# A change to a kernel

A Trainium2 kernel in Tile for eight cores. Each change is traced through the code before it is run; then its result is given, and at the end why.

## The inputs

From the reference program:

~~~python
kernel_name = 'mk_sandwich_d1_jaxref_r8_e93ccf'
~~~

The reference program's inputs, by name, type and shape, before any split over the cores:

~~~text
L0_attn_hidden_states: bfloat16 [2, 2048, 128]
L0_attn_q_w: bfloat16 [128, 128]
L0_attn_q_b: bfloat16 [128]
L0_attn_k_w: bfloat16 [128, 128]
L0_attn_k_b: bfloat16 [128]
L0_attn_v_w: bfloat16 [128, 128]
L0_attn_v_b: bfloat16 [128]
L0_attn_o_w: bfloat16 [128, 128]
L0_attn_o_b: bfloat16 [128]
L0_ffn_Wqkv: bfloat16 [6, 128, 3072]
L0_ffn_q_scale: bfloat16 [6, 64]
L0_ffn_k_scale: bfloat16 [6, 64]
L0_ffn_Wo: bfloat16 [6, 1024, 128]
L0_ffn_ln_g: bfloat16 [6, 128]
L0_ffn_ln_b: bfloat16 [6, 128]
L0_ffn_W1: bfloat16 [6, 128, 682]
L0_ffn_b1: bfloat16 [6, 682]
L0_ffn_W2: bfloat16 [6, 341, 128]
L0_ffn_b2: bfloat16 [6, 128]
~~~

## The kernel

This version passes the check below.

~~~python
import numpy as np
import ml_dtypes
import concourse.bass as bass
from contextlib import ExitStack
from concourse import mybir
from concourse.ap import AP
F32 = mybir.dt.float32
BF = mybir.dt.bfloat16
AF = mybir.ActivationFunctionType
OP = mybir.AluOpType
AX = mybir.AxisListType
NT = 768
NA = 832
DEPTH = 6
SPACE = 17.0
SYNC = mybir.DependencyInfo(mybir.DependencyClass.Sync, mybir.DependencyReason.DATA)
NEG = -30000.0
def input_shard_spec():
    return {}
def _bf(a):
    return np.ascontiguousarray(a).astype(ml_dtypes.bfloat16)
def _rot_tables():
    half = np.arange(0, 64, 2, dtype=np.float64)
    inv_freq = 1.0 / 10000.0 ** (half / 64)
    base = (half + 0.4 * 64) / (1.4 * 64)
    def mat(pos, sign):
        fr = pos * inv_freq
        sc = base ** (sign * pos / 16.0)
        c = np.cos(fr) * sc
        s = np.sin(fr) * sc
        m = np.zeros((128, 128))
        for h in range(2):
            o = 64 * h
            for d in range(32):
                m[o + d, o + d] = c[d]
                m[o + d + 32, o + d + 32] = c[d]
                m[o + d + 32, o + d] = -s[d]
                m[o + d, o + d + 32] = s[d]
        return m
    tq = np.stack([mat(p, 1.0) for p in range(64)], axis=1)
    tk = np.stack([mat(p, -1.0) for p in range(-32, 64)], axis=1)
    return _bf(tq), _bf(tk)
def _consts():
    kk = np.arange(128)[:, None]
    r64 = np.arange(64)[None, :]
    mA = np.where((kk >= r64) & (kk <= r64 + 64), 0.0, NEG)
    kb = (np.arange(128) % 64)[:, None]
    r32 = np.arange(32)[None, :]
    mB = np.where((kb >= r32) & (kb <= r32 + 32), 0.0, NEG)
    maskA = np.tile(mA, (1, 8))
    maskB = np.tile(mB, (1, 16))
    ident = np.eye(128)
    onesm = np.full((128, 128), 1.0 / 128)
    hm = np.zeros((128, 16))
    for h in range(16):
        hm[8 * h : 8 * h + 8, h] = 1.0
    return _bf(np.concatenate([maskA, maskB, ident, onesm, hm], axis=1))
def _valids():
    v = np.ones((8, 128, 32), np.float32)
    for c in range(8):
        vl = 0.0 if c % 4 == 0 else 1.0
        vr = 0.0 if c % 4 == 3 else 1.0
        v[c, :, 0] = vl
        v[c, :, 1] = vr
        for m in range(12):
            for p in range(128):
                a = 64 * m + p
                v[c, p, 2 + m] = vl if a < 288 else (vr if a >= 800 else 1.0)
        for f in range(1, 12):
            for p in range(128):
                s = 64 * f - 32 + 32 * (p // 64) + (p % 64)
                v[c, p, 14 + f] = vl if s < 256 else 1.0
    return v
def kernel(tc, ins, outs):
    nc = tc.nc
    out = outs[0]
    tq_np, tk_np = _rot_tables()
    c_np = _consts()
    d_tq = nc.inline_tensor(tq_np, name="rot_q")
    d_tk = nc.inline_tensor(tk_np, name="rot_k")
    d_c = nc.inline_tensor(c_np, name="cst_bf")
    d_v = nc.inline_tensor(_valids(), name="cst_valid")
    d_id = nc.inline_tensor(np.eye(128).astype(np.float32), name="cst_idf")
    x_flat = ins["L0_attn_hidden_states"][:, :, :].flatten_outer_dims()
    pid = nc.partition_id()
    own = pid * 512
    left = ((pid + 7) % 8) * 512
    right = ((pid + 1) % 8) * 512
    with ExitStack() as es:
        cp = es.enter_context(tc.tile_pool(name="cst", bufs=1))
        lw = es.enter_context(tc.tile_pool(name="lw", bufs=2))
        wp = es.enter_context(tc.tile_pool(name="work", bufs=2))
        pq = es.enter_context(tc.tile_pool(name="psQ", bufs=2, space=bass.MemoryType.PSUM))
        pr = es.enter_context(tc.tile_pool(name="psR", bufs=2, space=bass.MemoryType.PSUM))
        po = es.enter_context(tc.tile_pool(name="psO", bufs=2, space=bass.MemoryType.PSUM))
        pm = es.enter_context(tc.tile_pool(name="psM", bufs=2, space=bass.MemoryType.PSUM))
        dp = es.enter_context(tc.tile_pool(name="dram", bufs=3, space=bass.MemoryType.DRAM))
        nc.scalar.preload_act_table_set("natural_log_exp_and_others")
        lwA = lw.tile([128, 3072], BF, tag="wqkv", name="lwA")
        hT = lwA[:, 0:NA]
        QT = lwA[:, NA : 2 * NA]
        KT = lwA[:, 2 * NA : 3 * NA]
        waT = lwA[:, 3 * NA : 3 * NA + 512].rearrange("p (a b) -> p a b", b=128)
        xa = lw.tile([128, 7, 128], BF, tag="wo", name="xa")
        xr = cp.tile([128, 6, 128], BF, name="xr")
        vt = cp.tile([128, 32], F32, name="vt")
        cb = cp.tile([128, 512 + 512 + 128 + 128 + 16], BF, name="cb")
        idf = cp.tile([128, 128], F32, name="idf")
        wa = wp.tile([128, 4, 128], BF, tag="ge", name="wa")
        vob = cp.tile([128, 2, 128], BF, name="vob")
        pr1 = cp.tile([32, 128], BF, name="pr1")
        pr2 = cp.tile([36, 128], BF, name="pr2")
        qkb = cp.tile([128, 2, DEPTH, 64], BF, name="qkb")
        tq = cp.tile([128, 64, 128], BF, name="tq")
        tk = cp.tile([128, 96, 128], BF, name="tk")
        chunks = [(0, 128), (128, 128), (256, 85), (341, 128), (469, 128), (597, 85)]
        nc.gpsimd.memset(pr2[:], 0.0)
        nc.sync.dma_start(out=xa[:, 0:2, :], in_=x_flat[bass.ds(left + 224, 256), :].rearrange("(i p) d -> p i d", p=128))
        nc.sync.dma_start(out=xa[0:32, 2, :], in_=x_flat[bass.ds(left + 480, 32), :])
        nc.sync.dma_start(out=xa[32:128, 2, :], in_=x_flat[bass.ds(own, 96), :])
        nc.sync.dma_start(out=xa[:, 3:6, :], in_=x_flat[bass.ds(own + 96, 384), :].rearrange("(i p) d -> p i d", p=128))
        nc.sync.dma_start(out=xa[0:32, 6, :], in_=x_flat[bass.ds(own + 480, 32), :])
        nc.sync.dma_start(out=xa[32:64, 6, :], in_=x_flat[bass.ds(right, 32), :])
        nc.scalar.dma_start(out=cb[:], in_=d_c[:, :])
        for i, k in enumerate(("q_w", "k_w", "v_w", "o_w")):
            nc.scalar.dma_start(out=wa[:, i, :], in_=ins["L0_attn_" + k][:, :])
        nc.scalar.dma_start(out=vt[:], in_=d_v[bass.ds(pid, 1), :, :].rearrange("o p f -> (o p) f"))
        r = 30
        for k in ("q_b", "k_b"):
            nc.gpsimd.dma_start(out=pr1[r : r + 1, :], in_=ins["L0_attn_" + k][:].unsqueeze(0))
            r += 1
        for i, k in enumerate(("v_b", "o_b")):
            nc.gpsimd.dma_start(out=vob[:, i, :], in_=ins["L0_attn_" + k][:].unsqueeze(0).broadcast_to([128, 128]))
        r = 0
        for k in ("ln_g", "ln_b", "b2"):
            nc.sync.dma_start(out=pr1[r : r + 6, :], in_=ins["L0_ffn_" + k][:, :])
            r += 6
        for k in ("q_scale", "k_scale"):
            for h in range(2):
                nc.sync.dma_start(out=pr1[r : r + 6, 64 * h : 64 * h + 64], in_=ins["L0_ffn_" + k][:, :])
            r += 6
        nc.sync.dma_start(out=xr[:, 0:2, :], in_=x_flat[bass.ds(left + 256, 256), :].rearrange("(i p) d -> p i d", p=128))
        nc.sync.dma_start(out=xr[:, 2:6, :], in_=x_flat[bass.ds(own, 512), :].rearrange("(i p) d -> p i d", p=128))
        nc.sync.dma_start(out=idf[:], in_=d_id[:, :])
        for i, k in enumerate(("q_scale", "k_scale")):
            nc.sync.dma_start(
                out=qkb[:, i, :, :].rearrange("p l d -> p (l d)"),
                in_=ins["L0_ffn_" + k][:, :].rearrange("l d -> (l d)").unsqueeze(0).broadcast_to([128, 384]),
            )
        for i, (c0, cn) in enumerate(chunks):
            nc.sync.dma_start(out=pr2[6 * i : 6 * i + 6, 0:cn], in_=ins["L0_ffn_b1"][:, c0 : c0 + cn])
        maskA = cb[:, 0:512]
        maskB = cb[:, 512:1024]
        ident = cb[:, 1024:1152]
        onesm = cb[:, 1152:1280]
        hm = cb[:, 1280:1296]
        wqkv, wo, w1, w2 = [], [], [], []
        def load_weights(l):
            eng = nc.gpsimd if l else nc.sync
            t = lw.tile([128, 3072], BF, tag="wqkv", name=f"wqkv{l}")
            eng.dma_start(out=t[:], in_=ins["L0_ffn_Wqkv"][l, :, :])
            wqkv.append(t)
            t = lw.tile([128, 8, 128], BF, tag="wo", name=f"wo{l}")
            eng.dma_start(out=t[:], in_=ins["L0_ffn_Wo"][l, :, :].rearrange("(c p) o -> p c o", p=128))
            wo.append(t)
            t = lw.tile([128, 682], BF, tag="w1", name=f"w1{l}")
            eng.dma_start(out=t[:], in_=ins["L0_ffn_W1"][l, :, :])
            w1.append(t)
            t = lw.tile([128, 3, 128], BF, tag="w2", name=f"w2{l}")
            eng.dma_start(out=t[:, 0:2, :], in_=ins["L0_ffn_W2"][l, 0:256, :].rearrange("(c p) o -> p c o", p=128))
            eng.dma_start(out=t[0:85, 2, :], in_=ins["L0_ffn_W2"][l, 256:341, :])
            w2.append(t)
        eps5 = cp.tile([128, 1], F32, name="eps5")
        nc.vector.memset(eps5[:], 1e-5)
        mvA = wp.tile([128, 7, 2], F32, name="mvA", bufs=1)
        rsA = wp.tile([128, 7], F32, name="rsA", bufs=1)
        nc.vector.memset(mvA[:], 1.0)
        for i in range(7):
            n = 128 if i < 6 else 64
            st = wp.tile([128, 6], F32, tag="bst", name="bst", bufs=4)
            nc.vector.bn_stats(st[0:n], xa[0:n, i, :])
            nc.vector.bn_aggr(mvA[0:n, i, :], st[0:n])
        nc.scalar.activation(rsA[:], mvA[:, :, 1], AF.Ln, bias=eps5[:, 0:1])
        nc.scalar.activation(rsA[:], rsA[:], AF.Exp, scale=-0.5)
        for i in range(7):
            n = 128 if i < 6 else 64
            h = wp.tile([128, 128], BF, tag="onA", name="h")
            nc.vector.tensor_scalar(h[0:n, :], xa[0:n, i, :], mvA[0:n, i, 0:1], rsA[0:n, i : i + 1], OP.subtract, OP.mult)
            tp = pq.tile([128, 1024], BF, tag="q", name="tp")
            nc.tensor.transpose(tp[:, 0:n], h[0:n, :], ident[0:n, 0:n])
            nc.scalar.copy(hT[:, 128 * i : 128 * i + n], tp[:, 0:n])
        tpw = pr.tile([128, 1024], BF, tag="r", name="tpw")
        for i in range(4):
            nc.tensor.transpose(tpw[:, 128 * i : 128 * i + 128], wa[:, i, :], ident)
        nc.vector.tensor_copy(lwA[:, 3 * NA : 3 * NA + 512], tpw[:, 0:512])
        pr1x = cp.tile([32, 128], BF, name="pr1x")
        nc.vector.tensor_copy(pr1x[:], pr1[:])
        tp1 = pm.tile([128, 1024], BF, tag="m", name="tp1")
        nc.tensor.transpose(tp1[:, 0:32], pr1x[:], ident[0:32, 0:32])
        par1 = cp.tile([128, 32], F32, name="par1")
        nc.vector.tensor_copy(par1[:], tp1[:, 0:32])
        for j in range(2):
            sl = slice(416 * j, 416 * j + 416)
            pj = pr.tile([128, 512], F32, tag="r", name="pj")
            nc.tensor.matmul(pj[:, 0:416], waT[:, 0, :], hT[:, sl])
            nc.vector.tensor_scalar(QT[:, sl], pj[:, 0:416], par1[:, 30:31], 1.0 / np.sqrt(8.0), OP.add, OP.mult)
            pk = po.tile([128, 512], F32, tag="o", name="pk")
            nc.tensor.matmul(pk[:, 0:416], waT[:, 1, :], hT[:, sl])
            nc.scalar.activation(KT[:, sl], pk[:, 0:416], AF.Identity, bias=par1[:, 31:32])
        nc.vector.tensor_scalar(KT[:, 0:288], KT[:, 0:288], vt[:, 0:1], None, OP.mult)
        nc.vector.tensor_scalar(KT[:, 800:832], KT[:, 800:832], vt[:, 1:2], None, OP.mult)
        nc.gpsimd.tensor_copy(tk[:, 0, 0:1], hT[:, 0:1])
        nc.gpsimd.tensor_copy(tq[:, 0, 0:1], hT[:, 0:1])
        load_weights(0)
        nc.sync.dma_start(out=tk[:], in_=d_tk[:, :, :])
        nc.sync.dma_start(out=tq[:], in_=d_tq[:, :, :])
        def late_params():
            pr2x = wp.tile([36, 128], BF, tag="onA", name="pr2x")
            nc.vector.tensor_copy(pr2x[:], pr2[:])
            nc.tensor.transpose(tp1[:, 64:100], pr2x[:], ident[0:36, 0:36])
            nc.vector.tensor_copy(par2[:], tp1[:, 64:100])
            nc.vector.tensor_copy(lnb_bf[:], par1[:, 6:12])
            nc.vector.tensor_tensor(qk_t[:], par1[:, 18:30], par1[:, 18:30], OP.mult)
            nc.vector.tensor_scalar(qk_t[:], qk_t[:], 1e-12, 2e-6, OP.is_lt, OP.mult)
            nc.vector.tensor_tensor(qk_fix[:], par1[:, 18:30], qk_t[:], OP.add)
            nc.vector.tensor_tensor(qk_t[:], qk_fix[:], qk_fix[:], OP.mult)
            nc.vector.reciprocal(iqk2[:], qk_t[:])
            nc.gpsimd.memset(wss[:], 0.0)
            for i in range(4):
                for h in range(2):
                    nc.gpsimd.tensor_copy(wss[64 * h : 64 * h + 64, :, i, 4 * h + i], iqk2[64 * h : 64 * h + 64, 6 * (i // 2) : 6 * (i // 2) + 6])
            qkt = wp.tile([128, 768], BF, tag="ge", name="qkt")
            qkf = qkb[:].rearrange("p a l d -> p (a l d)")
            nc.gpsimd.tensor_tensor(qkt[:], qkf, qkf, OP.mult)
            nc.gpsimd.tensor_scalar(qkt[:], qkt[:], 1e-12, 2e-6, OP.is_lt, OP.mult)
            nc.gpsimd.tensor_tensor(qkf, qkf, qkt[:], OP.add)
        par2 = cp.tile([128, 36], F32, name="par2")
        lnb_bf = cp.tile([128, 6], BF, name="lnb_bf")
        qk_fix = cp.tile([128, 12], F32, name="qk_fix")
        qk_t = cp.tile([128, 12], F32, name="qk_t")
        iqk2 = cp.tile([128, 12], F32, name="iqk2")
        wss = cp.tile([128, DEPTH, 4, 32], BF, name="wss")
        def ln_tok(src, dst, n):
            st = wp.tile([128, 6], F32, tag="bst", name="bst", bufs=4)
            mv = wp.tile([128, 2], F32, tag="bmv", name="bmv", bufs=4)
            nc.vector.bn_stats(st[0:n], src)
            nc.vector.bn_aggr(mv[0:n], st[0:n])
            rs = wp.tile([128, 1], F32, tag="rs", name="rs", bufs=4)
            nc.scalar.activation(rs[0:n], mv[0:n, 1:2], AF.Ln, bias=eps5[0:n, 0:1])
            nc.scalar.activation(rs[0:n], rs[0:n], AF.Exp, scale=-0.5)
            nc.vector.tensor_scalar(dst, src, mv[0:n, 0:1], rs[0:n, 0:1], OP.subtract, OP.mult)
        x1 = cp.tile([128, 6, 128], F32, name="x1")
        zT = cp.tile([128, NT], F32, name="zT")
        xsA = cp.tile([128, NT + 1], BF, name="xs0")
        nc.gpsimd.memset(xsA[64:128, 0:1], 0.0)
        def skew(dst, src, a, b):
            nc.gpsimd.tensor_copy(dst[0:64, a:b], src[0:64, a:b])
            nc.gpsimd.tensor_copy(dst[64:128, a + 1 : b + 1], src[64:128, a:b])
            if a < 256 <= b:
                nc.vector.tensor_scalar(dst[64:128, 256:257], dst[64:128, 256:257], vt[64:128, 0:1], None, OP.mult)
        def tile_a(t):
            oA = po.tile([128, 16, 9], F32, tag="o", name="oA")
            for u in range(2):
                m = 2 * t + u
                QX = wp.tile([128, 16, 64], BF, tag="on", name="QX")
                (nc.vector if u else nc.gpsimd).tensor_tensor(
                    QX[:],
                    QT[:, 32 + 64 * m : 96 + 64 * m].unsqueeze(1).broadcast_to([128, 16, 64]),
                    hm.unsqueeze(2).broadcast_to([128, 16, 64]),
                    OP.mult,
                )
                pv = pq.tile([128, 512], F32, tag="q", name="pv")
                nc.tensor.matmul(pv[:, 0:128], hT[:, 64 * m : 64 * m + 128], waT[:, 2, :])
                va = wp.tile([128, 16, 9], BF, tag="va", name="va", bufs=3)
                nc.gpsimd.memset(va[:, :, 8:9], 1.0)
                nc.vector.tensor_tensor(
                    va[:, :, 0:8], pv[:, 0:128].rearrange("p (h d) -> p h d", d=8), vob[:, 0, :].rearrange("p (h d) -> p h d", d=8), OP.add
                )
                if m < 5 or m == 11:
                    nc.vector.tensor_scalar(va[:, :, 0:8], va[:, :, 0:8], vt[:, 2 + m : 3 + m], None, OP.mult)
                yield 0.7
                pT = wp.tile([128, 16, 64], BF, tag="pT", name="pTa", bufs=4)
                for k in range(2):
                    s = pr.tile([128, 512], F32, tag="r", name="s")
                    nc.tensor.matmul(s[:], ident, maskA, start=True, stop=False)
                    nc.tensor.matmul(
                        s[:], KT[:, 64 * m : 64 * m + 128], QX[:, 8 * k : 8 * k + 8, :].rearrange("p h q -> p (h q)"), start=False, stop=True
                    )
                    nc.scalar.activation(pT[:, 8 * k : 8 * k + 8, :].rearrange("p h q -> p (h q)"), s[:], AF.Exp)
                yield 1.3
                for h in range(16):
                    nc.tensor.matmul(oA[64 * u : 64 * u + 64, h, :], pT[:, h, :], va[:, h, :], start=(h == 0), stop=(h == 15), skip_group_check=True)
                yield 0.5
            rd = wp.tile([128, 16], F32, tag="rdA", name="rdA")
            nc.vector.reciprocal(rd[:], oA[:, :, 8])
            on = wp.tile([128, 16, 8], BF, tag="onA", name="onA")
            nc.vector.tensor_tensor(on[:], oA[:, :, 0:8], rd[:].unsqueeze(2).broadcast_to([128, 16, 8]), OP.mult)
            yield 1.0
            tp = pm.tile([128, 1024], BF, tag="m", name="tp")
            nc.tensor.transpose(tp[:, 0:128], on[:].rearrange("p h d -> p (h d)"), ident)
            aT = wp.tile([128, 128], BF, tag="aT", name="aT")
            nc.scalar.copy(aT[:], tp[:, 0:128])
            yield 0.7
            py = pm.tile([128, 512], F32, tag="m", name="py")
            nc.tensor.matmul(py[:, 0:128], aT[:], waT[:, 3, :])
            yo = wp.tile([128, 128], F32, tag="yo", name="yo")
            nc.vector.tensor_tensor(yo[:], py[:, 0:128], vob[:, 1, :], OP.add)
            yield 0.7
            yn = wp.tile([128, 128], F32, tag="yn", name="yn")
            ln_tok(yo[:], yn[:], 128)
            nc.vector.tensor_tensor(x1[:, t, :], yn[:], xr[:, t, :], OP.add)
            yield 2.2
            z = wp.tile([128, 128], F32, tag="yo", name="z")
            ln_tok(x1[:, t, :], z[:], 128)
            yield 2.0
            pz = pm.tile([128, 512], F32, tag="m", name="pz")
            nc.tensor.transpose(pz[:, 0:128], z[:], idf[:])
            nc.vector.tensor_copy(zT[:, 128 * t : 128 * t + 128], pz[:, 0:128])
            skew(xsA, zT, 128 * t, 128 * t + 128)
            yield 1.5
        x = zT
        layers = [dict() for _ in range(DEPTH + 1)]
        layers[0]["xs"] = xsA
        starts = [1, 1, 2, 2, 3, 3]
        def layer_prep(l):
            f0 = starts[l]
            for i in (1, 0):
                wv = wqkv[l][:, 1024 * i : 1024 * i + 1024].rearrange("p (h d) -> p h d", d=64)
                nc.gpsimd.tensor_tensor(wv, wv, qkb[:, i, l, :].unsqueeze(1).broadcast_to([128, 16, 64]), OP.mult)
            pb = pm.tile([128, 512], F32, tag="m", name="pb")
            for i, (c0, cn) in enumerate(chunks):
                nc.tensor.matmul(pb[0:cn, i : i + 1], w1[l][:, c0 : c0 + cn], lnb_bf[:, l : l + 1], start=True, stop=True, skip_group_check=True)
            b1e = wp.tile([128, 6], F32, tag="b1e", name="b1e")
            p2v = par2[:].rearrange("p (c l) -> p c l", l=6)
            for cs, cn in ((slice(0, 2), 128), (slice(3, 5), 128), (slice(2, 3), 85), (slice(5, 6), 85)):
                nc.vector.tensor_tensor(b1e[0:cn, cs], pb[0:cn, cs], p2v[0:cn, cs, l], OP.add)
            layers[l]["wqkf"] = wqkv[l]
            layers[l]["b1e"] = b1e
        def layer_tiles(l):
            f0 = starts[l]
            xsF = wp.tile([128, NT + 1], BF, tag="xsF", name="xsF")
            nc.gpsimd.memset(xsF[64:128, 64 * f0 : 64 * f0 + 1], 0.0)
            layers[l]["xsF"] = xsF
            if l < DEPTH - 1:
                xsN = wp.tile([128, NT + 1], BF, tag="xsA", name="xsA")
                nc.gpsimd.memset(xsN[:, 0 : 64 * f0], 0.0)
                nc.gpsimd.memset(xsN[64:128, 64 * f0 : 64 * f0 + 1], 0.0)
                layers[l + 1]["xs"] = xsN
        def block(l, bi, fa, fb):
            if bi == 0:
                layer_tiles(l)
            L = layers[l]
            xsA, xsF, wqkf, b1e = L["xs"], L["xsF"], L["wqkf"], L["b1e"]
            F = fb - fa
            n = 64 * F
            a = 64 * fa
            nk = n + 32
            J = (F + 1) // 2
            u = F / 4.0
            qkx = wp.tile([128, 16, 288], BF, tag="qkx", name="qkx")
            sqs = {}
            for c in (8, 9, 10, 11, 12, 13, 14, 15, 4, 5, 6, 7, 0, 1, 2, 3):
                p = pq.tile([128, 512], F32, tag="q", name="pqk")
                nc.tensor.matmul(p[:, 0:nk], wqkf[:, 128 * c : 128 * c + 128], xsA[:, a - 32 : a + n])
                nc.scalar.copy(qkx[:, c, 0:nk], p[:, 0:nk])
                if c % 4 == 3:
                    i = c // 4
                    sq = wp.tile([128, 4, 288], BF, tag="sq", name="sq", bufs=3)
                    sqs[i] = sq
                    eng = nc.gpsimd if i in (2, 1) else nc.vector
                    eng.tensor_tensor(sq[:, :, 0:nk], qkx[:, 4 * i : 4 * i + 4, 0:nk], qkx[:, 4 * i : 4 * i + 4, 0:nk], OP.mult)
                yield 0.35 * u
            yield 2.0 * u
            ss = pq.tile([128, 512], F32, tag="q", name="ss")
            for k, i in enumerate((2, 3, 1, 0)):
                for g in range(4):
                    nc.tensor.matmul(
                        ss[32 * g : 32 * g + 32, 0:nk], wss[:, l, i, :], sqs[i][:, g, 0:nk], start=(k == 0), stop=(k == 3), tile_position=(0, 32 * g)
                    )
            lns = wp.tile([128, 288], F32, tag="lns", name="lns")
            nc.vector.tensor_scalar(lns[:, 0:nk], ss[:, 0:nk], 1e-24, None, OP.max)
            nc.scalar.activation(lns[:, 0:nk], lns[:, 0:nk], AF.Ln)
            rin = wp.tile([128, 288], BF, tag="rin", name="rin")
            nc.scalar.activation(rin[:, 0:nk], lns[:, 0:nk], AF.Exp, scale=-0.5)
            rd_d = dp.tile([2, 4, 4, 288], BF, tag="rd_d", name="rd_d")
            for g in range(4):
                nc.sync.dma_start(out=rd_d[:, :, g, 0:nk].rearrange("h i n -> (h i) n"), in_=rin[32 * g : 32 * g + 8, 0:nk])
            rb = wp.tile([128, 16, 288], BF, tag="rb", name="rb")
            for i in (1, 0):
                for h in range(2):
                    src = rd_d[h : h + 1, 2 * i : 2 * i + 2, :, 0:nk].rearrange("h i g n -> h (i g) n").broadcast_to([64, 8, nk])
                    nc.sync.dma_start(out=rb[64 * h : 64 * h + 64, 8 * i : 8 * i + 8, 0:nk], in_=src)
            yield 2.0
            v1, v0 = [], []
            if bi == 0:
                vx = wp.tile([32, 16, 65], BF, tag="vx", name="vx", bufs=1)
                for k in range(2):
                    p = pq.tile([128, 512], F32, tag="q", name="pv0")
                    nc.tensor.matmul(p[0:32, :], xsA[:, a - 32 : a], wqkv[l][:, 2048 + 512 * k : 2560 + 512 * k])
                    nc.scalar.activation(vx[:, 8 * k : 8 * k + 8, 0:64], p[0:32].rearrange("p (h d) -> p h d", d=64), AF.Copy, scale=vt[0:32, 0:1])
                nc.vector.tensor_scalar(vx[:, :, 64:65], vt[0:32, 0:1].unsqueeze(1).broadcast_to([32, 16, 1]), 1e-30, None, OP.max)
                prev = vx[:, :, :]
            else:
                prev = L["vprev"]
            for j in range(J):
                tn = min(128, n - 128 * j)
                v = wp.tile([128, 16, 65], BF, tag="v1", name="v1", bufs=5)
                for k in range(2):
                    p = pq.tile([128, 512], F32, tag="q", name="pvv")
                    nc.tensor.matmul(p[0:tn, :], xsA[:, a + 128 * j : a + 128 * j + tn], wqkv[l][:, 2048 + 512 * k : 2560 + 512 * k])
                    pv3 = p[0:tn].rearrange("p (h d) -> p h d", d=64)
                    if fa < 4:
                        nc.scalar.activation(v[0:tn, 8 * k : 8 * k + 8, 0:64], pv3, AF.Copy, scale=vt[0:tn, 0:1])
                    else:
                        nc.scalar.copy(v[0:tn, 8 * k : 8 * k + 8, 0:64], pv3)
                if fa < 4:
                    nc.vector.tensor_scalar(v[0:tn, :, 64:65], vt[0:tn, 0:1].unsqueeze(1).broadcast_to([tn, 16, 1]), 1e-30, None, OP.max)
                else:
                    nc.gpsimd.memset(v[0:tn, :, 64:65], 1.0)
                w = wp.tile([128, 16, 65], BF, tag="v0", name="v0", bufs=4)
                nc.gpsimd.dma_start(out=w[0:32], in_=prev)
                nc.gpsimd.dma_start(out=w[32:tn], in_=v[0 : tn - 32])
                prev = v[tn - 32 : tn, :, :]
                v1.append(v)
                v0.append(w)
                yield 1.2
            L["vprev"] = prev
            yield 2.0
            qo = wp.tile([128, 8, F, 64], BF, tag="qo", name="qo")
            ko = wp.tile([128, 8, F, 96], BF, tag="ko", name="ko")
            per = min(512 // (8 * F), 16)
            for tab, cbase, pos0, cnt, dst in ((tk, 8, -32, 96, ko), (tq, 0, 0, 64, qo)):
                for r0 in range(0, cnt, per):
                    kk = min(per, cnt - r0)
                    p = pr.tile([128, 512], F32, tag="r", name="prot")
                    for r in range(kk):
                        pos = 32 + pos0 + r0 + r
                        nc.tensor.matmul(
                            p[:, 8 * F * r : 8 * F * r + 8 * F].rearrange("p (c f) -> p c f", f=F),
                            tab[:, r0 + r, :],
                            qkx[:, cbase : cbase + 8, pos : pos + 64 * (F - 1) + 1 : 64],
                            start=(r == 0),
                            stop=True,
                            skip_group_check=True,
                        )
                    rv = rb[:, cbase : cbase + 8, 32 + pos0 + r0 : 32 + pos0 + r0 + kk]
                    rv = AP(rv.tensor, rv.offset, [rv.ap[0], rv.ap[1], (64, F), rv.ap[2]])
                    nc.vector.tensor_tensor(
                        dst[:, :, :, r0 : r0 + kk], p[:, 0 : 8 * F * kk].rearrange("p (r c f) -> p c f r", c=8, f=F), rv, OP.mult
                    )
                    yield 0.6 * kk * F / 64.0
            pts = []
            for j in range(J):
                sp = [pr.tile([128, 512], F32, tag="r", name=f"s{e}") for e in range(2)]
                for e in range(2):
                    nc.tensor.matmul(sp[e][:], ident, maskB, start=True, stop=False, skip_group_check=True)
                for c in range(8):
                    for par in range(2):
                        for fi in range(min(2, F - 2 * j)):
                            for e in range(2):
                                nc.tensor.matmul(
                                    sp[e][64 * fi : 64 * fi + 64, 256 * par + 32 * c : 256 * par + 32 * c + 32],
                                    ko[64 * e : 64 * e + 64, c, 2 * j + fi, 32 * par : 32 * par + 64],
                                    qo[64 * e : 64 * e + 64, c, 2 * j + fi, 32 * par : 32 * par + 32],
                                    start=False,
                                    stop=True,
                                    skip_group_check=True,
                                )
                pT = wp.tile([128, 2, 512], BF, tag="pT", name="pT", bufs=4)
                for e in range(2):
                    nc.scalar.activation(pT[:, e, :], sp[e][:], AF.Exp, scale=8.0)
                pts.append(pT)
                yield 1.5
            oT = wp.tile([128, 8, 2, 2, 64], BF, tag="oT", name="oT", bufs=1)
            for fi in range(min(2, F)):
                Jf = (F - fi + 1) // 2
                np_ = 64 * Jf
                on = wp.tile([128, 16, 64], BF, tag="on", name="on")
                for h0, hn in ((0, 7), (7, 7), (14, 2)):
                    o = po.tile([128, 512], F32, tag="o", name="o")
                    ov = o[:, 0 : 65 * hn].rearrange("p (h d) -> p h d", d=65)
                    for hh in range(hn):
                        h = h0 + hh
                        for j in range(Jf):
                            for par in range(2):
                                r = 32 * (2 * j + par)
                                nc.tensor.matmul(
                                    ov[r : r + 32, hh, :],
                                    pts[j][64 * fi : 64 * fi + 64, h % 2, 256 * par + 32 * (h // 2) : 256 * par + 32 * (h // 2) + 32],
                                    (v1 if par else v0)[j][64 * fi : 64 * fi + 64, h, :],
                                    start=(hh == 0),
                                    stop=True,
                                    skip_group_check=True,
                                )
                    rd = wp.tile([128, 8], F32, tag="rd", name="rd", bufs=4)
                    nc.vector.reciprocal(rd[0:np_, 0:hn], ov[0:np_, :, 64])
                    nc.vector.tensor_tensor(
                        on[0:np_, h0 : h0 + hn, :], ov[0:np_, :, 0:64], rd[0:np_, 0:hn].unsqueeze(2).broadcast_to([np_, hn, 64]), OP.mult
                    )
                    yield 0.7
                tp = pm.tile([128, 1024], BF, tag="m", name="tp")
                for c in range(8):
                    nc.tensor.transpose(
                        tp[:, 128 * c : 128 * c + np_], on[0:np_, 2 * c : 2 * c + 2, :].rearrange("p h d -> p (h d)"), ident[0:np_, 0:np_]
                    )
                nc.scalar.copy(
                    oT[:, :, 0:Jf, fi, :],
                    tp[:].rearrange("p (c t) -> p c t", c=8)[:, :, 0:np_].rearrange("p c (j r) -> p c j r", r=64),
                )
                yield 1.0
            py = pm.tile([128, 512], F32, tag="m", name="py")
            for c in range(8):
                nc.tensor.matmul(py[:, 0:n], wo[l][:, c, :], oT[:, c, :, :, :].rearrange("p j f r -> p (j f r)")[:, 0:n], start=(c == 0), stop=(c == 7))
            nc.vector.tensor_tensor(x[:, a : a + n], py[:, 0:n], x[:, a : a + n], OP.add)
            skew(xsF, x, a, a + n)
            yield 2.5
            pmu = pm.tile([128, 512], F32, tag="m", name="pmu")
            nc.tensor.matmul(pmu[:, 0:n], onesm, xsF[:, a : a + n])
            xc = wp.tile([128, 256], BF, tag="xc", name="xc")
            nc.vector.tensor_tensor(xc[:, 0:n], xsF[:, a : a + n], pmu[:, 0:n], OP.subtract)
            x2 = wp.tile([128, 256], BF, tag="x2", name="x2")
            nc.gpsimd.tensor_tensor(x2[:, 0:n], xc[:, 0:n], xc[:, 0:n], OP.mult)
            yield 1.5
            nc.tensor.matmul(pmu[:, 256 : 256 + n], onesm, x2[:, 0:n])
            lv = wp.tile([128, 256], F32, tag="lv", name="lv")
            nc.scalar.activation(lv[:, 0:n], pmu[:, 256 : 256 + n], AF.Ln, bias=eps5[:, 0:1])
            rsd = wp.tile([128, 256], BF, tag="rsd", name="rsd")
            nc.scalar.activation(rsd[:, 0:n], lv[:, 0:n], AF.Exp, scale=-0.5)
            xn = wp.tile([128, 256], BF, tag="xn", name="xn")
            nc.vector.scalar_tensor_tensor(xn[:, 0:n], xc[:, 0:n], par1[:, l : l + 1], rsd[:, 0:n], OP.mult, OP.mult)
            yield 1.5
            hs = wp.tile([128, 3, 256], BF, tag="hs", name="hs")
            pg = po.tile([128, 512], F32, tag="o", name="pg")
            p3 = po.tile([128, 512], F32, tag="o", name="p3")
            pgv = [pg[:, 0:n], pg[:, 256 : 256 + n], p3[:, 0:n]]
            mm = None
            for i in range(3):
                cn = chunks[i][1]
                mm = nc.tensor.matmul(pgv[i][0:cn], w1[l][:, chunks[3 + i][0] : chunks[3 + i][0] + cn], xn[:, 0:n], start=True, stop=True)
            ge = wp.tile([128, 3, 256], BF, tag="ge", name="ge")
            gl = []
            for i in range(3):
                cn = chunks[i][1]
                gl.append(nc.scalar.activation(ge[0:cn, i, 0:n], pgv[i][0:cn], AF.Gelu, bias=b1e[0:cn, 3 + i : 4 + i]))
            for i in range(2):
                tc.add_manual_dep(gl[i].ins, mm.ins.name, SYNC, reason="gelu run")
            with tc.issue_after(gl[2].ins):
                nc.scalar.preload_act_table_set("natural_log_exp_and_others")
            nc.tensor.matmul(p3[0:85, 256 : 256 + n], w1[l][:, 256:341], xn[:, 0:n], start=True, stop=True)
            pa = po.tile([128, 512], F32, tag="o", name="pa")
            pav = [pa[:, 0:n], pa[:, 256 : 256 + n], p3[:, 256 : 256 + n]]
            for i in range(2):
                nc.tensor.matmul(pav[i], w1[l][:, chunks[i][0] : chunks[i][0] + 128], xn[:, 0:n], start=True, stop=True)
            for i in (2, 0, 1):
                cn = chunks[i][1]
                nc.vector.scalar_tensor_tensor(hs[0:cn, i, 0:n], pav[i][0:cn], b1e[0:cn, i : i + 1], ge[0:cn, i, 0:n], OP.add, OP.mult)
            yield 3.0
            p2 = pm.tile([128, 512], F32, tag="m", name="p2")
            for i in range(3):
                cn = chunks[i][1]
                nc.tensor.matmul(p2[:, 0:n], w2[l][0:cn, i, :], hs[0:cn, i, 0:n], start=(i == 0), stop=(i == 2))
            nc.vector.scalar_tensor_tensor(x[:, a : a + n], p2[:, 0:n], par1[:, 12 + l : 13 + l], x[:, a : a + n], OP.add, OP.add)
            if l < DEPTH - 1:
                skew(layers[l + 1]["xs"], x, a, a + n)
            yield 1.0
        mine = cp.tile([128, 4, 128], BF, name="mine")
        def final(t):
            pz = pm.tile([128, 512], F32, tag="m", name="pz")
            nc.tensor.transpose(pz[:, 0:128], x[:, 256 + 128 * t : 384 + 128 * t], idf[:])
            zf = wp.tile([128, 128], F32, tag="yo", name="zf")
            nc.vector.tensor_copy(zf[:], pz[:, 0:128])
            yield 0.5
            zn = wp.tile([128, 128], F32, tag="yn", name="zn")
            ln_tok(zf[:], zn[:], 128)
            nc.vector.tensor_tensor(mine[:, t, :], zn[:], x1[:, 2 + t, :], OP.add)
            yield 1.0
        def prep(l):
            if l == 0:
                late_params()
            else:
                load_weights(l)
            layer_prep(l)
            yield 0.1
        tasks = []
        for t in range(6):
            tasks.append((("A", t), [], 5.0, tile_a, (t,)))
            if t == 0:
                tasks.append((("prep", 0), [], 0.0, prep, (0,)))
            if t % 2 == 1:
                bi = t // 2
                fa, fb = ((1, 4), (4, 8), (8, 12))[bi]
                tasks.append((("B", 0, bi), [("A", t - 1), ("A", t), ("prep", 0)], 0.0, block, (0, bi, fa, fb)))
        for l in range(1, DEPTH):
            fr = [(starts[l], 4), (4, 8), (8, 12)]
            for bi, (fa, fb) in enumerate(fr):
                deps = [("B", l - 1, bi), ("prep", l)] + ([("B", l - 1, bi - 1)] if bi else [])
                tasks.append((("B", l, bi), deps, SPACE * max(0.5, (fb - fa) / 4.0), block, (l, bi, fa, fb)))
        out_tasks = []
        for tk_ in tasks:
            out_tasks.append(tk_)
            if tk_[0][0] == "B" and tk_[0][2] == 2 and tk_[0][1] < DEPTH - 1:
                l = tk_[0][1]
                pre = [("B", l - 1, 2)] if l else [("A", 5)]
                out_tasks.append((("prep", l + 1), pre, 0.0, prep, (l + 1,)))
        for t in range(4):
            out_tasks.append((("F", t), [("B", DEPTH - 1, 1 + t // 2)], 0.0, final, (t,)))
        done_at = {}
        live = []
        ready_t = 0.0
        nxt = 0
        while nxt < len(out_tasks) or live:
            cand = None
            if nxt < len(out_tasks):
                key, deps, space, fn, args = out_tasks[nxt]
                if all(d in done_at for d in deps):
                    cand = max([ready_t] + [done_at[d] for d in deps])
            tl = min((z[0] for z in live), default=None)
            if cand is not None and (tl is None or cand <= tl):
                live.append([cand, nxt, fn(*args), key])
                ready_t = cand + space
                nxt += 1
                continue
            it = min(live, key=lambda z: (z[0], z[1]))
            try:
                it[0] += next(it[2])
            except StopIteration:
                live.remove(it)
                done_at[it[3]] = it[0]
        every = wp.tile([128, 8, 512], BF, tag="rb", name="every")
        with tc.collective(replica_groups=[list(range(8))], shared_outs=[every[:]], sems=1) as cc:
            (recv,) = cc.sems
            cc.remote_dma_broadcast_einops(every[:], mine[:].rearrange("p t d -> p (t d)"), remote_sem=recv, repeat="R p f -> S p R f")
            cc.wait_inc(recv, 16, acquire=[every[:]])
        nc.sync.dma_start(
            out=out[:, :, :].flatten_outer_dims().rearrange("(r t p) d -> p r t d", t=4, p=128),
            in_=every[:].rearrange("p r (t d) -> p r t d", d=128),
        )
~~~

## The check

Each version is built for the chip and then run in the instruction-level simulator with its race detector on. The run must end, and the outputs must be finite and agree with the reference within bounds. A version can fail by a data race, a semaphore race, a deadlock, NaN or inf, wrong values, a read of memory that it has not written, or a refusal by the build. The simulator fills memory that was never written with NaN and refuses most reads of bytes that still belong to an earlier tile. Tile gives a tile its slot at its first write; tiles of one tag take their slots in the order in which the code first writes them, while other ready work may be reordered; a deadlock over slots is found when the kernel is built. The race detector takes semaphore waits and drains, with what follows from them, as order. Queue order serves between TensorE's matmuls and transposes, except in the row-tile case below; on another engine it does not order a compute instruction's write after an earlier compute instruction's read, whatever the distance. It also counts as data races, when nothing orders them, two engines on one PSUM bank and 32-partition quadrant, reads included; two matmuls from different row tiles of one tiling mode into one bank and quadrant; and two Pool instructions in which different Q7 cores both read or both write the same 16 partitions, the cores being counted from each operand's start partition. A wait on an engine's compute instruction covers its earlier compute instructions. Most reads of SBUF or PSUM bytes last written under another tensor's name are refused, padding included.

## Change 1, to the kernel above

~~~diff
--- before.py
+++ after.py
@@ -12,7 +12,6 @@
 NT = 768
 NA = 832
 DEPTH = 6
-SPACE = 17.0
 SYNC = mybir.DependencyInfo(mybir.DependencyClass.Sync, mybir.DependencyReason.DATA)
 NEG = -30000.0
 def input_shard_spec():
@@ -71,6 +70,56 @@
                 s = 64 * f - 32 + 32 * (p // 64) + (p % 64)
                 v[c, p, 14 + f] = vl if s < 256 else 1.0
     return v
+def trace(tasks):
+    free = dict.fromkeys(("pe", "act", "dve", "pool", "sp"), 0.0)
+    room = dict(qkx=2, ko=2, v=2, oT=1)
+    freed = {k: 0.0 for k in room}
+    done_at = {}
+    live = []
+    waiting = list(enumerate(tasks))
+    while waiting or live:
+        for it in list(waiting):
+            idx, (key, deps, space, fn, args) = it
+            if all(d in done_at for d in deps):
+                waiting.remove(it)
+                live.append(dict(t=max([space] + [done_at[d] for d in deps]), idx=idx, g=fn(*args), key=key, step=None))
+        best = None
+        for z in live:
+            if z["step"] is None:
+                try:
+                    z["step"] = next(z["g"])
+                    if z["step"][0] not in ("acq", "rel"):
+                        z["step"] = ("run",) + z["step"]
+                except StopIteration:
+                    z["step"] = ("end",)
+            k = z["step"]
+            if k[0] == "acq":
+                if room[k[1]] == 0:
+                    continue
+                st = max(z["t"], freed[k[1]])
+            elif k[0] == "run":
+                st = max([z["t"]] + [free[e] for e in k[2]])
+            else:
+                st = z["t"]
+            if best is None or (st, z["idx"]) < best[0]:
+                best = ((st, z["idx"]), z)
+        (st, _), z = best
+        k = z["step"]
+        z["step"] = None
+        if k[0] == "end":
+            live.remove(z)
+            done_at[z["key"]] = z["t"]
+        elif k[0] == "acq":
+            room[k[1]] -= 1
+            z["t"] = st
+        elif k[0] == "rel":
+            room[k[1]] += 1
+            freed[k[1]] = z["t"]
+        else:
+            for e, d in k[2].items():
+                free[e] = max(free[e], st) + d
+            z["t"] = st + k[1]
+    return done_at
 def kernel(tc, ins, outs):
     nc = tc.nc
     out = outs[0]
@@ -278,7 +327,7 @@
                 )
                 if m < 5 or m == 11:
                     nc.vector.tensor_scalar(va[:, :, 0:8], va[:, :, 0:8], vt[:, 2 + m : 3 + m], None, OP.mult)
-                yield 0.7
+                yield 0.8, dict(dve=0.9, pool=0.9, pe=0.1)
                 pT = wp.tile([128, 16, 64], BF, tag="pT", name="pTa", bufs=4)
                 for k in range(2):
                     s = pr.tile([128, 512], F32, tag="r", name="s")
@@ -287,37 +336,37 @@
                         s[:], KT[:, 64 * m : 64 * m + 128], QX[:, 8 * k : 8 * k + 8, :].rearrange("p h q -> p (h q)"), start=False, stop=True
                     )
                     nc.scalar.activation(pT[:, 8 * k : 8 * k + 8, :].rearrange("p h q -> p (h q)"), s[:], AF.Exp)
-                yield 1.3
+                yield 1.6, dict(pe=0.9, act=1.0)
                 for h in range(16):
                     nc.tensor.matmul(oA[64 * u : 64 * u + 64, h, :], pT[:, h, :], va[:, h, :], start=(h == 0), stop=(h == 15), skip_group_check=True)
-                yield 0.5
+                yield 0.6, dict(pe=0.5)
             rd = wp.tile([128, 16], F32, tag="rdA", name="rdA")
             nc.vector.reciprocal(rd[:], oA[:, :, 8])
             on = wp.tile([128, 16, 8], BF, tag="onA", name="onA")
             nc.vector.tensor_tensor(on[:], oA[:, :, 0:8], rd[:].unsqueeze(2).broadcast_to([128, 16, 8]), OP.mult)
-            yield 1.0
+            yield 0.8, dict(dve=0.4)
             tp = pm.tile([128, 1024], BF, tag="m", name="tp")
             nc.tensor.transpose(tp[:, 0:128], on[:].rearrange("p h d -> p (h d)"), ident)
             aT = wp.tile([128, 128], BF, tag="aT", name="aT")
             nc.scalar.copy(aT[:], tp[:, 0:128])
-            yield 0.7
+            yield 0.7, dict(pe=0.1, act=0.2)
             py = pm.tile([128, 512], F32, tag="m", name="py")
             nc.tensor.matmul(py[:, 0:128], aT[:], waT[:, 3, :])
             yo = wp.tile([128, 128], F32, tag="yo", name="yo")
             nc.vector.tensor_tensor(yo[:], py[:, 0:128], vob[:, 1, :], OP.add)
-            yield 0.7
+            yield 0.7, dict(pe=0.1, dve=0.2)
             yn = wp.tile([128, 128], F32, tag="yn", name="yn")
             ln_tok(yo[:], yn[:], 128)
             nc.vector.tensor_tensor(x1[:, t, :], yn[:], xr[:, t, :], OP.add)
-            yield 2.2
+            yield 2.2, dict(act=0.3, dve=0.8)
             z = wp.tile([128, 128], F32, tag="yo", name="z")
             ln_tok(x1[:, t, :], z[:], 128)
-            yield 2.0
+            yield 2.0, dict(act=0.3, dve=0.6)
             pz = pm.tile([128, 512], F32, tag="m", name="pz")
             nc.tensor.transpose(pz[:, 0:128], z[:], idf[:])
             nc.vector.tensor_copy(zT[:, 128 * t : 128 * t + 128], pz[:, 0:128])
             skew(xsA, zT, 128 * t, 128 * t + 128)
-            yield 1.5
+            yield 1.5, dict(pe=0.2, dve=0.2, pool=0.5)
         x = zT
         layers = [dict() for _ in range(DEPTH + 1)]
         layers[0]["xs"] = xsA
@@ -357,6 +406,7 @@
             nk = n + 32
             J = (F + 1) // 2
             u = F / 4.0
+            yield "acq", "qkx"
             qkx = wp.tile([128, 16, 288], BF, tag="qkx", name="qkx")
             sqs = {}
             for c in (8, 9, 10, 11, 12, 13, 14, 15, 4, 5, 6, 7, 0, 1, 2, 3):
@@ -368,9 +418,10 @@
                     sq = wp.tile([128, 4, 288], BF, tag="sq", name="sq", bufs=3)
                     sqs[i] = sq
                     eng = nc.gpsimd if i in (2, 1) else nc.vector
+                    yield 0.0, dict(pool=4 * nk * 2.17e-3) if i in (2, 1) else dict(dve=4 * nk * 0.52e-3 + 0.07)
                     eng.tensor_tensor(sq[:, :, 0:nk], qkx[:, 4 * i : 4 * i + 4, 0:nk], qkx[:, 4 * i : 4 * i + 4, 0:nk], OP.mult)
-                yield 0.35 * u
-            yield 2.0 * u
+                yield 0.06 + 0.00083 * nk, dict(pe=nk / 2400, act=0.06 + 0.00083 * nk)
+            yield 1.0, {}
             ss = pq.tile([128, 512], F32, tag="q", name="ss")
             for k, i in enumerate((2, 3, 1, 0)):
                 for g in range(4):
@@ -390,7 +441,9 @@
                 for h in range(2):
                     src = rd_d[h : h + 1, 2 * i : 2 * i + 2, :, 0:nk].rearrange("h i g n -> h (i g) n").broadcast_to([64, 8, nk])
                     nc.sync.dma_start(out=rb[64 * h : 64 * h + 64, 8 * i : 8 * i + 8, 0:nk], in_=src)
-            yield 2.0
+            yield 2.2, dict(pe=0.002 * nk, dve=0.3, act=0.7, sp=4.0)
+            yield "acq", "v"
+            t_dma = 6.0
             v1, v0 = [], []
             if bi == 0:
                 vx = wp.tile([32, 16, 65], BF, tag="vx", name="vx", bufs=1)
@@ -400,6 +453,8 @@
                     nc.scalar.activation(vx[:, 8 * k : 8 * k + 8, 0:64], p[0:32].rearrange("p (h d) -> p h d", d=64), AF.Copy, scale=vt[0:32, 0:1])
                 nc.vector.tensor_scalar(vx[:, :, 64:65], vt[0:32, 0:1].unsqueeze(1).broadcast_to([32, 16, 1]), 1e-30, None, OP.max)
                 prev = vx[:, :, :]
+                yield 1.2, dict(pe=0.43, act=1.15)
+                t_dma -= 1.2
             else:
                 prev = L["vprev"]
             for j in range(J):
@@ -423,9 +478,11 @@
                 prev = v[tn - 32 : tn, :, :]
                 v1.append(v)
                 v0.append(w)
-                yield 1.2
+                yield 1.2, dict(pe=0.43, act=1.15, pool=1.1)
+                t_dma -= 1.2
             L["vprev"] = prev
-            yield 2.0
+            yield max(t_dma, 0.0), {}
+            yield "acq", "ko"
             qo = wp.tile([128, 8, F, 64], BF, tag="qo", name="qo")
             ko = wp.tile([128, 8, F, 96], BF, tag="ko", name="ko")
             per = min(512 // (8 * F), 16)
@@ -448,7 +505,9 @@
                     nc.vector.tensor_tensor(
                         dst[:, :, :, r0 : r0 + kk], p[:, 0 : 8 * F * kk].rearrange("p (r c f) -> p c f r", c=8, f=F), rv, OP.mult
                     )
-                    yield 0.6 * kk * F / 64.0
+                    yield 0.08 + 0.0085 * kk * F, dict(pe=kk * 0.027, dve=0.08 + 0.0083 * kk * F)
+            yield "rel", "qkx"
+            yield 0.7, {}
             pts = []
             for j in range(J):
                 sp = [pr.tile([128, 512], F32, tag="r", name=f"s{e}") for e in range(2)]
@@ -470,7 +529,10 @@
                 for e in range(2):
                     nc.scalar.activation(pT[:, e, :], sp[e][:], AF.Exp, scale=8.0)
                 pts.append(pT)
-                yield 1.5
+                yield 1.8, dict(pe=1.75, act=1.0)
+            yield "rel", "ko"
+            yield 0.8, {}
+            yield "acq", "oT"
             oT = wp.tile([128, 8, 2, 2, 64], BF, tag="oT", name="oT", bufs=1)
             for fi in range(min(2, F)):
                 Jf = (F - fi + 1) // 2
@@ -497,7 +559,7 @@
                     nc.vector.tensor_tensor(
                         on[0:np_, h0 : h0 + hn, :], ov[0:np_, :, 0:64], rd[0:np_, 0:hn].unsqueeze(2).broadcast_to([np_, hn, 64]), OP.mult
                     )
-                    yield 0.7
+                    yield 0.09 * hn + 0.02, dict(pe=hn * Jf * 0.04, dve=0.09 * hn + 0.02)
                 tp = pm.tile([128, 1024], BF, tag="m", name="tp")
                 for c in range(8):
                     nc.tensor.transpose(
@@ -507,20 +569,23 @@
                     oT[:, :, 0:Jf, fi, :],
                     tp[:].rearrange("p (c t) -> p c t", c=8)[:, :, 0:np_].rearrange("p c (j r) -> p c j r", r=64),
                 )
-                yield 1.0
+                yield 0.6, dict(pe=0.45, act=1.0)
+            yield "rel", "v"
+            yield 1.0, {}
             py = pm.tile([128, 512], F32, tag="m", name="py")
             for c in range(8):
                 nc.tensor.matmul(py[:, 0:n], wo[l][:, c, :], oT[:, c, :, :, :].rearrange("p j f r -> p (j f r)")[:, 0:n], start=(c == 0), stop=(c == 7))
             nc.vector.tensor_tensor(x[:, a : a + n], py[:, 0:n], x[:, a : a + n], OP.add)
             skew(xsF, x, a, a + n)
-            yield 2.5
+            yield "rel", "oT"
+            yield 2.4, dict(pe=n / 300, dve=0.35, pool=0.7)
             pmu = pm.tile([128, 512], F32, tag="m", name="pmu")
             nc.tensor.matmul(pmu[:, 0:n], onesm, xsF[:, a : a + n])
             xc = wp.tile([128, 256], BF, tag="xc", name="xc")
             nc.vector.tensor_tensor(xc[:, 0:n], xsF[:, a : a + n], pmu[:, 0:n], OP.subtract)
             x2 = wp.tile([128, 256], BF, tag="x2", name="x2")
             nc.gpsimd.tensor_tensor(x2[:, 0:n], xc[:, 0:n], xc[:, 0:n], OP.mult)
-            yield 1.5
+            yield 1.6, dict(pe=0.1, dve=0.3, pool=0.6)
             nc.tensor.matmul(pmu[:, 256 : 256 + n], onesm, x2[:, 0:n])
             lv = wp.tile([128, 256], F32, tag="lv", name="lv")
             nc.scalar.activation(lv[:, 0:n], pmu[:, 256 : 256 + n], AF.Ln, bias=eps5[:, 0:1])
@@ -528,7 +593,7 @@
             nc.scalar.activation(rsd[:, 0:n], lv[:, 0:n], AF.Exp, scale=-0.5)
             xn = wp.tile([128, 256], BF, tag="xn", name="xn")
             nc.vector.scalar_tensor_tensor(xn[:, 0:n], xc[:, 0:n], par1[:, l : l + 1], rsd[:, 0:n], OP.mult, OP.mult)
-            yield 1.5
+            yield 1.9, dict(pe=0.1, act=0.7, dve=0.4)
             hs = wp.tile([128, 3, 256], BF, tag="hs", name="hs")
             pg = po.tile([128, 512], F32, tag="o", name="pg")
             p3 = po.tile([128, 512], F32, tag="o", name="p3")
@@ -554,7 +619,7 @@
             for i in (2, 0, 1):
                 cn = chunks[i][1]
                 nc.vector.scalar_tensor_tensor(hs[0:cn, i, 0:n], pav[i][0:cn], b1e[0:cn, i : i + 1], ge[0:cn, i, 0:n], OP.add, OP.mult)
-            yield 3.0
+            yield 3.6, dict(pe=0.65, act=3.6, dve=1.2)
             p2 = pm.tile([128, 512], F32, tag="m", name="p2")
             for i in range(3):
                 cn = chunks[i][1]
@@ -562,28 +627,28 @@
             nc.vector.scalar_tensor_tensor(x[:, a : a + n], p2[:, 0:n], par1[:, 12 + l : 13 + l], x[:, a : a + n], OP.add, OP.add)
             if l < DEPTH - 1:
                 skew(layers[l + 1]["xs"], x, a, a + n)
-            yield 1.0
+            yield 1.7, dict(pe=0.33, dve=0.4, pool=0.7)
         mine = cp.tile([128, 4, 128], BF, name="mine")
         def final(t):
             pz = pm.tile([128, 512], F32, tag="m", name="pz")
             nc.tensor.transpose(pz[:, 0:128], x[:, 256 + 128 * t : 384 + 128 * t], idf[:])
             zf = wp.tile([128, 128], F32, tag="yo", name="zf")
             nc.vector.tensor_copy(zf[:], pz[:, 0:128])
-            yield 0.5
+            yield 0.6, dict(pe=0.2, dve=0.2)
             zn = wp.tile([128, 128], F32, tag="yn", name="zn")
             ln_tok(zf[:], zn[:], 128)
             nc.vector.tensor_tensor(mine[:, t, :], zn[:], x1[:, 2 + t, :], OP.add)
-            yield 1.0
+            yield 2.0, dict(act=0.3, dve=0.8)
         def prep(l):
             if l == 0:
                 late_params()
             else:
                 load_weights(l)
             layer_prep(l)
-            yield 0.1
+            yield 3.0, dict(pool=7.0)
         tasks = []
         for t in range(6):
-            tasks.append((("A", t), [], 5.0, tile_a, (t,)))
+            tasks.append((("A", t), [], 0.0, tile_a, (t,)))
             if t == 0:
                 tasks.append((("prep", 0), [], 0.0, prep, (0,)))
             if t % 2 == 1:
@@ -594,7 +659,7 @@
             fr = [(starts[l], 4), (4, 8), (8, 12)]
             for bi, (fa, fb) in enumerate(fr):
                 deps = [("B", l - 1, bi), ("prep", l)] + ([("B", l - 1, bi - 1)] if bi else [])
-                tasks.append((("B", l, bi), deps, SPACE * max(0.5, (fb - fa) / 4.0), block, (l, bi, fa, fb)))
+                tasks.append((("B", l, bi), deps, 0.0, block, (l, bi, fa, fb)))
         out_tasks = []
         for tk_ in tasks:
             out_tasks.append(tk_)
@@ -604,28 +669,7 @@
                 out_tasks.append((("prep", l + 1), pre, 0.0, prep, (l + 1,)))
         for t in range(4):
             out_tasks.append((("F", t), [("B", DEPTH - 1, 1 + t // 2)], 0.0, final, (t,)))
-        done_at = {}
-        live = []
-        ready_t = 0.0
-        nxt = 0
-        while nxt < len(out_tasks) or live:
-            cand = None
-            if nxt < len(out_tasks):
-                key, deps, space, fn, args = out_tasks[nxt]
-                if all(d in done_at for d in deps):
-                    cand = max([ready_t] + [done_at[d] for d in deps])
-            tl = min((z[0] for z in live), default=None)
-            if cand is not None and (tl is None or cand <= tl):
-                live.append([cand, nxt, fn(*args), key])
-                ready_t = cand + space
-                nxt += 1
-                continue
-            it = min(live, key=lambda z: (z[0], z[1]))
-            try:
-                it[0] += next(it[2])
-            except StopIteration:
-                live.remove(it)
-                done_at[it[3]] = it[0]
+        print('MODEL', {k: round(v) for k, v in trace(out_tasks).items()})
         every = wp.tile([128, 8, 512], BF, tag="rb", name="every")
         with tc.collective(replica_groups=[list(range(8))], shared_outs=[every[:]], sems=1) as cc:
             (recv,) = cc.sems
~~~

### Trace

1. The diff, in order.
   - `SPACE` goes away. Its only other use, the task spacing in `tasks.append`, is replaced by `0.0`.
   - `trace(tasks)` is new host code. It decides in what order the generators are advanced, and so the order in which the code writes tiles.
   - In `tile_a`, yields become `(time, engine dict)`. No tile, tag or shape changes there.
   - In `block`, `"acq"`/`"rel"` yields for `qkx`, `v`, `ko` and `oT` are added, along with extra yields before `sq` and after `vx`.
   - `final` and `prep` get new yield values.
   - The A and B tasks get space 0, where A had 5.0.
   - The old launch loop is replaced by `trace(out_tasks)` inside a print.
   - No device instruction, operand, PSUM bank or semaphore is edited. Only emission order changes, and with it the order of first writes within `on`, `va`, `o`, `r`, `pT`, `q` and `qkx`.

2. Does every yield fit the unpacking? `next(z["g"])` gives a tuple. `"acq"` and `"rel"` pairs such as `("acq", "qkx")` are kept, and anything else becomes `("run", time, dict)`. The `sq` yield reads `0.0, dict(...) if ... else dict(...)`, which parses as a pair whose second part is the conditional. `yield 1.0, {}` gives an empty list in `[free[e] for e in k[2]]`. `room` and `freed` share the names qkx, ko, v and oT, matching the yields. Nothing fails there.

3. Can `best` stay None, so that `(st, _), z = best` raises? Blocks acquire in the fixed order qkx, v, ko, oT. They release qkx after rotation, ko after scores, v after the transposes and oT after `skew(xsF...)`. A holder of a later resource never asks for an earlier one, so whoever is furthest along can move. The model itself has no cycle.

4. Could `B(0,1)` read `layers[0]["xsF"]` or `L["vprev"]` before `B(0,0)` sets it? The deps do not name it. By the model's numbers A1 ends about 2 µs before A3, and the first block has nk = 224 against 288, so its QK phase is shorter. `B(0,0)` therefore appears to stay ahead. No KeyError shows for layer 0; later layers inherit the same lead and were not walked step by step.

5. First pass of `trace`. The launch loop goes over all `waiting` and takes every task whose deps are met. `("A", t)` has deps `[]` for t = 0..5, and `prep 0` has `[]` too. With space 0.0, all seven are live at once: A0, prep0, A1, A2, A3, A4, A5. The old loop started each A 5.0 later than the one before.

6. When is code emitted? `if z["step"] is None: z["step"] = next(z["g"])` runs for every live task before `best` is chosen. Choosing settles the model time of a segment already written; it does not gate the emission of a live task's first segment. So in this first pass the first segment (u = 0) of all six A tiles is written out, with prep 0 between A0 and A1. The order of first writes so far:
   - `on` (QX): A0u0, A1u0, A2u0, A3u0, A4u0, A5u0.
   - `va`: the same six.
   - `q` (pv): the same six.

   Every u1 tile comes after all of these.

7. Next picks. A0 at 0.0 uses dve 0.9, pool 0.9 and pe 0.1, giving t = 0.8. Its second segment is emitted: s twice in `r`, and pTa. That is picked at 0.8, giving t = 2.4, and the third segment is emitted: oA(A0). At 0.9 prep0 (idx 1) beats A1 (idx 2) and pushes pool to 7.9. A0 at 2.4 goes to 3.0 and emits QX(A0u1) and va(A0u1). At 7.9 A0 wins by idx and emits its u1 scores, two more `r` tiles and a pT. A1 is picked only at 8.8, so its u0 scores are emitted after A0's u1 scores. Orders: `r` is A0u0, A0u0, A0u1, A0u1, A1u0, ...; `o` is oA(A0), oA(A1), oA(A2), ....

8. Do the slots allow this? Tag `on` has the pool's `bufs=2`. QX(A0u0) and QX(A1u0) take them. A0u0's scores read the first, and QX(A2u0) takes its slot. QX(A3u0) then needs QX(A1u0) or QX(A2u0) read by its scores, and those write `s` tiles in `r`, also two slots.

   In `r`, the two A0u1 tiles come before A1u0's. Their first write is `nc.tensor.matmul(s[:], ident, maskA, start=True, stop=False)`, which needs no QX, so they can take both slots. They are freed only after `AF.Exp` reads them, which follows the matmul on QX(A0u1). QX(A0u1) is seventh in `on`, behind QX(A3u0). The chain runs: QX(A3u0) waits on A1u0's scores, these wait on an `r` slot, that waits on QX(A0u1), and that waits on QX(A3u0). This is a cycle.

9. Might reordering save it? Other ready work may move, but first writes within one tag keep code order, and each link in step 8 is either a tag order or a data need. If A0u1's `s` tiles had not been written, A1u0's would still stand behind them in `r`. The cycle holds either way.

10. A second cycle, independent of `r`. `va` has `bufs=3` and `oA` is in `po` with `bufs=2`. A0u0 and A1u0 can drain into oA(A0) and oA(A1), after which `va` holds A2u0, A3u0 and A4u0. Their PV matmuls need oA(A2) and later, so oA(A0) or oA(A1) must be released. That needs the u = 1 PV of A0 or A1, which reads va(A0u1), seventh in `va` behind A5u0, or va(A1u1), behind that one. A5u0 needs one of the three held slots. This is also a cycle.

11. Do the new `room` counts cover these tags? `room = dict(qkx=2, ko=2, v=2, oT=1)` names only block resources, and `tile_a` yields no `"acq"`. Nothing bounds how many A tiles interleave.

12. The remaining places: block tags are reached only after A tiles end, so they come later. The end of the kernel (`every`, the broadcast) is unaltered. Dependencies still follow emission order, and tasks still run after their listed deps, so no separate value fault was found.

13. Weighing: no operand or memory rule is broken. The fault is in the order of first writes: six u0 fronts are written ahead of any u1, over two `on`, two `r`, three `va` and two `o` slots. It does not depend on timing on the chip and would be met when the kernel is built. The forecast is a slot deadlock.

Verdict before the run: it deadlocks (chance of passing: 4 in 100).

### Result

The version deadlocked.

~~~text
concourse.bass_interp.DeadlockException: Deadlock detected!
Tile xsF_4108 (needed by I-4109, InstMemset from kernel.py::391) is waiting for a slot of tag 'xsF' (without tag= or offset=, a tile's tag is its name) of pool 'work' (bufs=2); all of that tag's slots are held by xsF_2154, xsF_810.
Tile xsA_4110 (needed by I-4111, InstMemset from kernel.py::395) is waiting for a slot of tag 'xsA' (without tag= or offset=, a tile's tag is its name) of pool 'work' (bufs=2); all of that tag's slots are held by xsA_2156, xsA_812.
Tile s_433 (needed by I-434, InstMatmult from kernel.py::334) is waiting for a slot of tag 'r' of pool 'psR' (bufs=2); all of that tag's slots are held by s_408, s_412.
Tile pv_401 (needed by I-402, InstMatmult from kernel.py::322) is waiting for a slot of tag 'q' of pool 'psQ' (bufs=2); all of that tag's slots are held by pv_361, pv_369.
Tile QX_351 (needed by I-352, InstTensorTensor from kernel.py::315) is waiting for a slot of tag 'on' of pool 'work' (bufs=2); all of that tag's slots are held by QX_333, QX_342.
Tile va_363 (needed by I-365, InstTensorTensor from kernel.py::325) is waiting for a slot of tag 'va' (without tag= or offset=, a tile's tag is its name) of pool 'work' (bufs=3); all of that tag's slots are held by va_337, va_346, va_355.
Tile wqkv1_1424 (needed by I-1425, InstDMACopy from kernel.py::210) is waiting for a slot of tag 'wqkv' of pool 'lw' (bufs=2); all of that tag's slots are held by lwA_125, wqkv0_264.
Tile wo2_3233 (needed by I-3234, InstDMACopy from kernel.py::213) is waiting for a slot of tag 'wo' of pool 'lw' (bufs=2); all of that tag's slots are held by wo0_266, wo1_1426.
Tile w12_3235 (needed by I-3236, InstDMACopy from kernel.py::216) is waiting for a slot of tag 'w1' of pool 'lw' (bufs=2); all of that tag's slots are held by w10_268, w11_1428.
Tile w22_3237 (needed by I-3238, InstDMACopy from kernel.py::219) is waiting for a slot of tag 'w2' of pool 'lw' (bufs=2); all of that tag's slots are held by w20_270, w21_1430.
[cut]
~~~

## Trying a fix

Steps 8, 10 and 11 found this fault: s_433 behind s_408 and s_412 is the r link, QX_351 behind QX_333 and QX_342 the on link, and va_363 behind three va tiles the second cycle. A repair must bound interleaved A fronts, which a room count does inside the model.

~~~diff
--- before.py
+++ after.py
@@ -73,5 +73,5 @@
 def trace(tasks):
     free = dict.fromkeys(("pe", "act", "dve", "pool", "sp"), 0.0)
-    room = dict(qkx=2, ko=2, v=2, oT=1)
+    room = dict(qkx=2, ko=2, v=2, oT=1, oA=1)
     freed = {k: 0.0 for k in room}
     done_at = {}
@@ -309,4 +309,5 @@
                 nc.vector.tensor_scalar(dst[64:128, 256:257], dst[64:128, 256:257], vt[64:128, 0:1], None, OP.mult)
         def tile_a(t):
+            yield "acq", "oA"
             oA = po.tile([128, 16, 9], F32, tag="o", name="oA")
             for u in range(2):
@@ -345,4 +346,5 @@
             on = wp.tile([128, 16, 8], BF, tag="onA", name="onA")
             nc.vector.tensor_tensor(on[:], oA[:, :, 0:8], rd[:].unsqueeze(2).broadcast_to([128, 16, 8]), OP.mult)
+            yield "rel", "oA"
             yield 0.8, dict(dve=0.4)
             tp = pm.tile([128, 1024], BF, tag="m", name="tp")
~~~

Only the holder of oA writes QX, va, s and oA, so one front stands in those tags at a time and each u=1 follows its own u=0. Ties go to the lower index, which keeps the A tiles in order. The new order puts prep 0 before A0 and lets late A tiles meet early blocks over q, r, on, pT, o and m; by the model's times the counts hold. Two blocks sharing three sq slots remain the main risk. Chance of passing: 79 in 100.

The patched version passed the check.

The run confirms that the build no longer deadlocks and that the blocks' tags hold; the patched version was not run on a chip. "va_363 behind three va tiles the second cycle" is false: those are likely A1 to A3, queued behind the first cycle. The patch cures the fault but gives up interleaving two tiles' attention. Also to mend: `("B", 0, 1)` does not list `("B", 0, 0)`, whose `vprev` it reads.

## Why change 1 failed

The deciding rule is the check's: tiles of one tag are first written in code order. Before the change, launches in list order and the spacing 5.0 protected these lines, since one tile's two halves summed to 2 × (0.7 + 1.3 + 0.5) = 5.0. The new launch loop keeps neither the list order nor any spacing.

On a chip. The build stops while the instructions are being ordered, so no program exists and nothing reaches a chip.

The trace in hindsight. The forecast was right, by the right cause. Steps 6 to 8 decided it: the six u = 0 fronts first, then A0's u = 1 scores ahead of A1's in `r`. The recount gives the same 0.8, 2.4, 0.9 and 7.9. Step 7's 8.8 is false: A0's u = 1 scores are picked at 8.7 with `pe=0.9`, and A1's front also needs `pe`, so A1 is picked at 9.6. For the same reason prep 0 at 0.9 beats A1 by time, since A1 could start only at 1.7, and not by index. The order of first writes is the same.

The space that step 1 names is taken by the new loop only as an earliest start. Step 5's last sentence is false: the old loop held A2 and A4 behind the launches of `("B", 0, 0)` and `("B", 0, 1)` in the list, so they started much more than 5.0 after A1 and A3.

Step 12 is false: "block tags are reached only after A tiles end". `("B", 0, 0)` waits only for A0, A1 and prep 0, so later A tiles can still be live.

Step 10's `va`/`o` cycle follows from the code but was likely not the state met: the holders of `va` are likely A1 to A3, not A2 to A4. The patched version lacks it, as one A tile at a time is between its first QX and the last read of its `oA`. The KeyError doubt of step 4 did not occur: the build got past emission. Its "about 2 µs" is too small, since the model played on ends A3 well over 2 µs after A1, but the order it rests on holds.

To carry over. When a change replaces the loop that interleaves generator tasks, list the order of first writes per tag and check that the tasks allowed in flight together fit each tag's slots. A model that limits only some resources, or only model time, does not bound the rest.
